# A change to a kernel

A Trainium2 kernel in raw Bass. Each change is traced through the code before it is run; then its result is given, and at the end why.

## The inputs

From the reference program:

~~~python
kernel_name = 'mk_metaformer_d1_conv_nhwc256_r4_212c16'
~~~

The reference program's inputs, by name, type and shape:

~~~text
x: float32 [8, 16, 16, 64]
L0_conv_w_in: float32 [64, 64]
L0_conv_b_in: float32 [64]
L0_conv_dw_kernel: float32 [3, 3, 1, 64]
L0_conv_dw_bias: float32 [64]
L0_conv_ln_gamma: float32 [64]
L0_conv_ln_beta: float32 [64]
L0_conv_w_off: float32 [64, 144]
L0_conv_b_off: float32 [144]
L0_conv_w_mask: float32 [64, 72]
L0_conv_b_mask: float32 [72]
L0_conv_w_out: float32 [64, 64]
L0_conv_b_out: float32 [64]
L0_ffn_Wr: float32 [64, 8]
L0_ffn_br: float32 [8]
L0_ffn_ln_g: float32 [8, 64]
L0_ffn_ln_b: float32 [8, 64]
L0_ffn_W1: float32 [8, 64, 256]
L0_ffn_b1: float32 [8, 256]
L0_ffn_W2: float32 [8, 256, 64]
L0_ffn_b2: float32 [8, 64]
~~~

## The kernel

This version passes the check below. Parts that the changes do not touch are left out, as marked.

~~~python
from contextlib import ExitStack
import concourse.bass as bass
from concourse import mybir
F32 = mybir.dt.float32
F16 = mybir.dt.float16
ALU = mybir.AluOpType
ACT = mybir.ActivationFunctionType
AX = mybir.AxisListType
P = 128
B, H, W, C = 8, 16, 16, 64
G, K2 = 8, 9
GC = C // G
Q = G // 2
S = G * K2
TILES = B * H * W // P
PAIRS = B // 2
TP = TILES // PAIRS
HW = H * W
CELLS, LOC = 4, 5
KC = H * CELLS
NV = GC * 2 * LOC
NP = Q * K2
TR = 4
NG = NP // TR
PB = 6
NBK = NP // PB
WC = 3
SC = S // WC
E, HID = 8, 256
HC = HID // P
HR = 4
DR = 3
W_SCALE = 2.0 ** 8
V_SCALE = 2.0 ** 6
Z_SCALE = 2.0 ** 8
W1_SCALE = 2.0 ** 6
X_SCALE = 2.0 ** 6
LINKS = 41
BR = 33
NR = 97
PE_AT = {"samples_t": 1, "project_out": 4, "router_t": 9, "router": 11, "experts_t": 12, "outputs_t": 28,
         "input_t": 4, "convolve": 8, "project_in": 7, "conv_t": 14, "offsets": 16,
         "expert_in": [18, 19, 20, 21, 22, 23, 24, 25] + [26, 27, 28, 29, 30, 31, 32, 33],
         "expert_out": [21, 21, 22, 23, 24, 25, 26, 27] + [30, 30, 31, 31, 32, 33, 34, 35],
         "bias_1": [3, 5, 7, 9]}
ACT_AT = {"samples_out": 2, "z_out": 10, "router_exp": 16, "zn_out": 13, "outputs_out": 27,
          "pad_image": 5, "block_diagonal": 8, "conv_gelu": 15, "tap_exp": 20, "hat_x_abs": 21, "hat_x": 21,
          "hidden": [20, 20, 21, 22, 23, 24, 25, 26] + [27, 28, 29, 30, 31, 32, 33, 34],
          "row_abs": [23, 25, 27, 30], "row_hat": [24, 26, 28, 31], "row_high": [24, 26, 29, 32],
          "w1_high": [9, 11, 13],
          "row_abs_0": [-1, -1, 4, 12], "row_hat_0": [-1, -1, 5, 13], "row_high_0": [-1, -1, 6, 14]}
DVE_AT = {"input_moments": 0, "input_norm": 2, "input_low": 4, "conv_moments": 5, "image_low": 7, "conv_norm": 8, "coordinates": 12,
          "cells": 13, "row_distance": [14, 15, 16, 17], "tap_weights": 18,
          "residual": 3, "inner_norm": 5, "zn_norm": 7, "zn_low": 9, "route": 9, "expert_weights": 11, "combine": 19,
          "row_distance_0": [-1, -1, -1, 3], "bias_1": [2, 3, 4, 6], "w1_scale": 6, "w1_low": 9}
POOL_AT = {"rstd0": 1, "rstd1": 5, "rstd2": 2, "rstd3": 4, "hat_low": [8, 9, 10, 11],
           "hat_low_0": [-1, 1, 3, 6]}
TAP_SUM_AT = [2, 3, 4, 5]
def first(i):
    return isinstance(i, int) and i == 0
def last(i):
    return isinstance(i, int) and i == PAIRS - 1
CI = {}
# ... lines 64 to 68 left out
NCONST = _at
def build(nc, x, affine, taps, biases, vectors, W1, b1, W2, b2, table, out):
    x_d = x.rearrange("b h w c -> (b h w) c").rearrange("(t p) c -> p t c", p=P)
    out_d = out.rearrange("b h w c -> (b h w) c").rearrange("(t p) c -> p t c", p=P)
    with ExitStack() as ctx:
        def sb(name, shape, dtype=F32):
            return ctx.enter_context(nc.sbuf_tensor(name, shape, dtype))
        def bank(name):
            return ctx.enter_context(nc.psum_tensor(name, [P, 512], F32))
        def sem(name):
            return ctx.enter_context(nc.semaphore(name))
        const = sb("const", [P, NCONST])
        x_tok = sb("x_tok", [P, TILES, C])
        aff = sb("aff", [C + 1, 2 * C + 3 * S + E])
        w_in_s = aff[0:C, 0:C]
# ... lines 84 to 88 left out
        w_in_high = sb("w_in_high", [P, C], F16)
        w_in_low = sb("w_in_low", [C, C], F16)
# ... lines 91 to 104 left out
        before = const[:, CI["before"][0]:CI["before"][1]]
# ... lines 106 to 110 left out
        vbase = [const[:, CI["vbase"][0] + h * S:CI["vbase"][0] + (h + 1) * S]
                 .rearrange("p (q k g) -> p q k g", q=Q, g=2) for h in range(2)]
# ... lines 113 to 120 left out
        xn = sb("xn", [P, TP, C])
# ... lines 122 to 178 left out
        ga_ps = [bank(f"ga_ps{r}") for r in range(2)]
        m_ps = [bank(f"m_ps{r}") for r in range(4)]
        s_x = sem("s_x")
        s_tab = sem("s_tab")
        s_wa = sem("s_wa")
        s_wd = sem("s_wd")
        s_set = sem("s_set")
        s_zero = sem("s_zero")
        s_full = sem("s_full")
        s_dwd = sem("s_dwd")
# ... lines 189 to 197 left out
        s_xn = sem("s_xn")
# ... lines 199 to 217 left out
        s_hat = sem("s_hat")
        s_hlo = sem("s_hlo")
        s_vlo = sem("s_vlo")
        s_ysb = sem("s_ysb")
        s_yt = sem("s_yt")
        s_oneh = sem("s_oneh")
        s_wx = sem("s_wx")
# ... lines 225 to 247 left out
        s_y_rd = sem("s_y_rd")
        s_out = sem("s_out")
        s_st_out = sem("s_st_out")
        N_X, N_TAB, N_WA, N_WD = 16, 16, 16 * 4, 16 * 4
        block = ctx.enter_context(nc.Block())
        @block.sync
        def _(sp):
            sp.dma_start(x_tok[:], x_d).then_inc(s_x, 16)
            sp.dma_start(const[:], table).then_inc(s_tab, 16)
            sp.dma_start(dw_bc.rearrange("p k c -> p (k c)"), taps.to_broadcast([P, K2 * C])).then_inc(s_wa, 16)
            sp.dma_start(aff[:], affine).then_inc(s_wa, 16)
            sp.dma_start(vec[:], vectors).then_inc(s_wa, 16)
            sp.dma_start(bias_raw[:].rearrange("o n c -> o (n c)"), biases).then_inc(s_wa, 16)
            sp.dma_start(w1_raw, W1).then_inc(s_wd, 16)
            sp.dma_start(bias_1, b1).then_inc(s_wd, 16)
            sp.dma_start(w2_s[:].rearrange("p a c -> p (a c)"), W2).then_inc(s_wd, 16)
            sp.dma_start(b2_bc[:], b2.to_broadcast([P, E * C])).then_inc(s_wd, 16)
            with sp.Fori(0, B) as b:
                sp.wait_ge(s_out, b + 1)
                sp.dma_start(out_d[:, bass.ds(2 * b, 2), :], out_s[:, bass.ds(2 * b, 2), :]).then_inc(s_st_out, 16)
            sp.wait_ge(s_st_out, 16 * B)
        @block.gpsimd
        def _(pool):
# ... lines 271 to 274 left out
            pool.memset(inside[:, :, 0:1], 0.0).then_inc(s_zero, 1)
            pool.wait_ge(s_tab, N_TAB)
            pool.wait_ge(s_var[0], 1)
            pool.tensor_tensor(ln_rstd[0][:], ln_var[0][:], mhalf, ALU.pow).then_inc(s_rstd[0], 1)
# ... lines 279 to 288 left out
            def rstd(n, count):
                pool.wait_ge(s_var[n], count)
                pool.tensor_tensor(ln_rstd[n][:], ln_var[n][:], mhalf, ALU.pow).then_inc(s_rstd[n], 1)
            def hat_low(a, t):
                pool.wait_ge(s_haty, TP * a + t + 1)
                words = hat_part[:, bass.ds(a % 2, 1), t * (S * H):(t + 1) * (S * H), :]
                pool.tensor_tensor(words[:, :, :, 0].rearrange("p o n -> p (o n)"), dv[t % DR][:].rearrange("p s y -> p (s y)"),
                                   words[:, :, :, 1].rearrange("p o n -> p (o n)"), ALU.subtract).then_inc(s_hlo, 1)
            def body(j, has_a, has_d):
                for c in range(TP * WC):
                    if c % WC == 0:
                        pool.wait_ge(s_hlo, TP * j + c // WC + 1)
                    if c == 0:
                        pool.wait_ge(s_oneh, j + 1)
                    if c >= 2 or not first(j):
                        pool.wait_ge(s_tr, j * (TP * NG) + (c - 1) * (NG // WC))
                    pool.tensor_tensor(wk[c % 2][:],
                                       hat_y[:, bass.ds(j % 2, 1), c * SC:(c + 1) * SC, :].rearrange("p o s y -> p (o s) y")
                                       .unsqueeze(3).to_broadcast([P, SC, H, CELLS]),
                                       onehot[:, bass.ds(j % 2, 1), c * SC:(c + 1) * SC, :].rearrange("p o s y -> p (o s) y")
                                       .unsqueeze(2).to_broadcast([P, SC, H, CELLS]),
                                       ALU.mult).then_inc(s_wk, 1)
                    if c == POOL_AT["rstd0"] and has_a:
                        rstd(0, j + 2)
                    if c == POOL_AT["rstd2"] and has_d:
                        rstd(2, j)
                    if c == POOL_AT["rstd1"] and has_a:
                        rstd(1, j + 2)
                    if c == POOL_AT["rstd3"] and has_d:
                        rstd(3, j)
                    for t in range(TP):
                        if first(j) and c == POOL_AT["hat_low_0"][t]:
                            hat_low(0, t)
                        if has_a and c == POOL_AT["hat_low"][t]:
                            hat_low(j + 1, t)
# ... lines 324 to 332 left out
        def _(dve):
            chain = [0, 0]
            def link(ins):
                chain[1] += 1
                ins.then_inc(s_chain, 1)
                dve.wait_ge(s_chain, chain[0] + chain[1])
            def moments(n, src, eps, read=None):
                link(dve.tensor_reduce(ln_sum[n][:], src, axis=AX.X, op=ALU.add))
                link(dve.tensor_scalar(ln_mean[n][:], ln_sum[n][:], 1.0 / C, None, ALU.mult))
# ... lines 342 to 348 left out
                link(dve.tensor_reduce(ln_ss[n][:], ln_sq[:], axis=AX.X, op=ALU.add))
                dve.tensor_scalar(ln_var[n][:], ln_ss[n][:], 1.0 / C, eps, ALU.mult, ALU.add).then_inc(s_var[n], 1)
            def normalise(n, dst, count, done):
                dve.wait_ge(s_rstd[n], count)
                dve.tensor_tensor(dst, ln_xc[n][:], ln_rstd[n][:].unsqueeze(2).to_broadcast([P, TP, C]),
                                  ALU.mult).then_inc(done, 1)
            def input_moments(a):
                link(dve.tensor_copy(x_in[:], x_tok[:, bass.ds(a * TP, TP), :]))
                moments(0, x_in[:], 1e-6)
            def input_low(a):
                dve.wait_ge(s_xhi, a + 1)
                src = m_ps[0][0:C, :].rearrange("c (i y x) -> c i y x", i=2, y=H)
                for dx in range(3):
                    lo, hi = max(0, 1 - dx), min(W, W + 1 - dx)
                    ins = dve.tensor_tensor(xpad[C:P, dx, :, 1:H + 1, lo:hi], src[:, :, :, lo + dx - 1:hi + dx - 1],
                                            xpad[0:C, dx, :, 1:H + 1, lo:hi], ALU.subtract)
                ins.then_inc(s_xpad, 1)
            def conv_moments(a):
                dve.wait_ge(s_conv, a + 1)
                moments(1, m_ps[2][:, 0:TP * C].rearrange("p (t c) -> p t c", c=C), 1e-6 * X_SCALE ** 2, (s_conv_rd, a + 1))
            def om_tile(t):
                return m_ps[2 + t // 2][:, 256 * (t % 2):256 * (t % 2) + 3 * S]
            def image_low(a):
                dve.wait_ge(s_vblk, a + 1)
                for i in range(2):
                    for g in range(2):
                        src = m_ps[3 - 3 * i][g * KC:(g + 1) * KC, 0:LOC * C].rearrange("p (l q g c) -> p g q c l", l=LOC, q=Q, g=2)
                        lo, hi = (v[g * KC:(g + 1) * KC, bass.ds(2 * a + i, 1), :, :, g, :]
                                  .rearrange("p o q c l -> p (o q) c l") for v in (v_lo, v_hi))
                        ins = dve.tensor_tensor(lo, src[:, g, :, :, :], hi, ALU.subtract)
                ins.then_inc(s_vlo, 1)
            def coordinates(a):
                dve.wait_ge(s_om, a + 1)
                for t in range(TP):
                    off = om_tile(t)[:, 0:2 * S].rearrange("p (q g k o) -> p q k g o", q=Q, g=2, k=K2)
                    dve.tensor_tensor(u[:, t, :].rearrange("p (q k g) -> p q k g", q=Q, g=2), off[:, :, :, :, 0],
                                      ubase, ALU.add)
                    dve.tensor_tensor(v[:, t, :].rearrange("p (q k g) -> p q k g", q=Q, g=2), off[:, :, :, :, 1],
                                      vbase[t % 2], ALU.add)
                    ins = dve.tensor_reduce(mx[:, t, :], om_tile(t)[:, 2 * S:3 * S].rearrange("p (g k) -> p g k", k=K2),
                                            axis=AX.X, op=ALU.max)
                link(ins)
                for t in range(TP):
                    ins = dve.tensor_tensor(es[:, t, :].rearrange("p (q k g) -> p q k g", q=Q, g=2),
                                            om_tile(t)[:, 2 * S:3 * S].rearrange("p (q g k) -> p q k g", q=Q, g=2),
                                            mx[:, t, :].rearrange("p (q g) -> p q g", g=2).unsqueeze(2)
                                            .to_broadcast([P, Q, K2, 2]), ALU.subtract)
                ins.then_inc(s_es, 1)
            def cells(a):
                uf = u[:].rearrange("p t s -> p (t s)").unsqueeze(2)
                link(dve.tensor_tensor(past[:, :, 1:CELLS], uf.to_broadcast([P, TP * S, CELLS - 1]),
                                       thr.to_broadcast([P, TP * S, CELLS - 1]), ALU.is_ge))
                if not first(a):
                    dve.wait_ge(s_wk, (a - 1) * (TP * WC))
                dve.tensor_tensor(onehot[:, bass.ds(a % 2, 1), :, :].rearrange("p o s c -> p (o s) c"), past[:, :, 0:CELLS],
                                  past[:, :, 1:CELLS + 1], ALU.subtract).then_inc(s_oneh, 1)
                link(dve.tensor_reduce(cell[:], past[:, :, 1:CELLS], axis=AX.X, op=ALU.add))
                link(dve.scalar_tensor_tensor(uloc[:], cell[:], -4.0, u[:].rearrange("p t s -> p (t s)"),
                                              ALU.mult, ALU.add))
                dve.tensor_tensor(dl[:], uloc[:].unsqueeze(2).to_broadcast([P, TP * S, LOC]),
                                  loc.to_broadcast([P, TP * S, LOC]), ALU.subtract).then_inc(s_dl, 1)
            def row_distance(a, t):
                if t >= DR or not first(a):
                    dve.wait_ge(s_hlo, TP * a + (t - DR if t >= DR else 0) + (1 if t >= DR else 0))
                dve.tensor_tensor(dv[t % DR][:], v[:, t, :].unsqueeze(2).to_broadcast([P, S, H]),
                                  pix.to_broadcast([P, S, H]), ALU.subtract).then_inc(s_dv, 1)
            def tap_weights(a):
                dve.wait_ge(s_ex, a + 1)
                exv = ex[:].rearrange("p t (q k g) -> p (t q) k g", q=Q, g=2)
                link(dve.tensor_reduce(esum[:], exv.rearrange("p q k g -> p q g k"), axis=AX.X, op=ALU.add))
                link(dve.reciprocal(rsum[:], esum[:]))
                link(dve.tensor_tensor(mask.rearrange("p (q k g) -> p q k g", k=K2, g=2), exv,
                                       rsum[:].unsqueeze(2).to_broadcast([P, TP * Q, K2, 2]), ALU.mult))
                dve.wait_ge(s_hx, a + 1)
                dve.tensor_tensor(wx[:, bass.ds(a % 2, 1), :, :].rearrange("p o n (g l) -> p (o n g) l", l=LOC),
                                  dl[:], mask.unsqueeze(2).to_broadcast([P, TP * S, LOC]),
                                  ALU.mult).then_inc(s_wx, 1)
            def weigh(j, t, n):
                dve.wait_ge(s_ga, j * (TP * NG) + t * NG + -(-(n + 1) * PB // TR))
                dve.tensor_tensor(
                    prod[t % 2][:, n * PB:(n + 1) * PB, :, :],
                    ga_ps[n % 2][:, 0:PB * NV].rearrange("p (n c l) -> p n c l", n=PB, c=GC),
                    wx[:, bass.ds(j % 2, 1), t * NP + n * PB:t * NP + (n + 1) * PB, :].rearrange("p o n l -> p (o n) l")
                    .unsqueeze(2).to_broadcast([P, PB, GC, 2 * LOC]), ALU.mult).then_inc(s_ga_rd, 1)
            def tap_sum(j, t, q):
                dve.wait_ge(s_ga_rd, j * (TP * NBK) + t * NBK + TAP_SUM_AT[q] + 1)
                if t == 0 and q == 0 and not first(j):
                    dve.wait_ge(s_sT, j)
                ins = dve.tensor_reduce(
                    samp[:, t, 2 * q:2 * q + 2, :],
                    prod[t % 2][:, q * K2:(q + 1) * K2, :, :].rearrange("p k c (g l) -> p g c k l", g=2),
                    axis=AX.XY, op=ALU.add)
                if t == TP - 1 and q == Q - 1:
                    ins.then_inc(s_samp, 1)
            def add_bias_1(q):
                n = slice(q * 512, (q + 1) * 512)
                dve.wait_ge(s_lnb_ps, q + 1)
                dve.tensor_tensor(bias_1[:, n], m_ps[1][C:C + 1, :], bias_1[:, n], ALU.add).then_inc(s_bias, 1)
            def scale_w1():
                dve.wait_ge(s_lnb_ps, HR)
# ... lines 449 to 452 left out
            def low_w1():
# ... lines 454 to 456 left out
                dve.scalar_tensor_tensor(w1_low[NR - 1:NR, :], bias_1, W1_SCALE, w1_low[C:C + 1, :],
                                         ALU.mult, ALU.subtract).then_inc(s_w1, 1)
            def residual(d, weighed=None):
                dve.wait_ge(s_proj, d + 1)
                if last(d):
# ... lines 462 to 464 left out
                dve.tensor_tensor(x2[:], m_ps[1][:, 0:TP * C].rearrange("p (t c) -> p t c", c=C),
                                  x_tok[:, bass.ds(d * TP, TP), :], ALU.add).then_inc(s_x2, 1)
                dve.wait_ge(s_x2, d + 1)
                moments(2, x2[:], 1e-5)
            def inner_norm(d):
                normalise(2, z[:], d + 1, s_z)
                dve.wait_ge(s_z, d + 1)
                moments(3, z[:], 1e-5)
            def zn_low(d):
                dve.wait_ge(s_znt, d + 1)
                dve.scalar_tensor_tensor(zn_both[C:P, :], m_ps[0][0:C, :], Z_SCALE, zn_both[0:C, :],
                                         ALU.mult, ALU.subtract).then_inc(s_znl, 1)
            def route(d):
                dve.wait_ge(s_lg, d + 1)
                dve.tensor_copy(lg[:], m_ps[1][:, 0:TP * E].rearrange("p (t e) -> p t e", e=E)).then_inc(s_lg_rd, 1)
                dve.wait_ge(s_lg_rd, d + 1)
                link(dve.tensor_reduce(lmax[:], lg[:], axis=AX.X, op=ALU.max))
                dve.tensor_tensor(le[:], lg[:], lmax[:].unsqueeze(2).to_broadcast([P, TP, E]),
                                  ALU.subtract).then_inc(s_le, 1)
                for t in range(TP):
                    other = lg[:, t, :].unsqueeze(1).to_broadcast([P, E, E])
                    own = lg[:, t, :].unsqueeze(2).to_broadcast([P, E, E])
                    dve.tensor_tensor(cmp_gt[:, t, :, :], other, own, ALU.is_gt)
                    ins = dve.tensor_tensor(cmp_eq[:, t, :, :], other, own, ALU.is_equal)
                link(ins)
                link(dve.tensor_tensor(cmp_eq[:].rearrange("p t i j -> p t (i j)"), cmp_eq[:].rearrange("p t i j -> p t (i j)"),
                                       before.unsqueeze(1).to_broadcast([P, TP, E * E]), ALU.mult))
                dve.tensor_reduce(rank[:], cmp_gt[:], axis=AX.X, op=ALU.add)
                link(dve.tensor_reduce(rank_eq[:], cmp_eq[:], axis=AX.X, op=ALU.add))
                link(dve.tensor_tensor(rank[:], rank[:], rank_eq[:], ALU.add))
                link(dve.tensor_scalar(top[:], rank[:], 2.0, None, ALU.is_lt))
            def expert_weights(d):
                dve.wait_ge(s_lx, d + 1)
                link(dve.tensor_tensor(ptop[:], lx[:], top[:], ALU.mult))
                link(dve.tensor_reduce(psm[:], ptop[:], axis=AX.X, op=ALU.add))
                link(dve.reciprocal(prs[:], psm[:]))
                link(dve.tensor_tensor(wexp[:], ptop[:], prs[:].unsqueeze(2).to_broadcast([P, TP, E]), ALU.mult))
            def combine(d, i):
                dve.wait_ge(s_yt, 2 * d + i + 1)
                for t in range(2):
                    ins = dve.tensor_tensor(yb[:, t * E:(t + 1) * E, :],
                                            m_ps[2 + t][:, :].rearrange("p (e c) -> p e c", c=C),
                                            b2_bc[:].rearrange("p (e c) -> p e c", c=C), ALU.add)
                ins.then_inc(s_y_rd, 1)
                dve.wait_ge(s_y_rd, 2 * d + i + 1)
                wv = wexp[:, 2 * i:2 * i + 2, :].rearrange("p t e -> p (t e)").unsqueeze(2)
                link(dve.tensor_tensor(yb[:], yb[:],
                                       wv.to_broadcast([P, 2 * E, C]), ALU.mult))
                link(dve.tensor_reduce(ysum[:], yb[:].rearrange("p (t e) c -> p t c e", e=E), axis=AX.X, op=ALU.add))
                dve.tensor_tensor(out_s[:, bass.ds(d * TP + 2 * i, 2), :], ysum[:], x2[:, 2 * i:2 * i + 2, :], ALU.add).then_inc(s_out, 1)
            def body(j, has_a, has_d):
                dve.wait_ge(s_wx, j + 1)
                for m in range(TP * NBK):
                    if has_a:
                        if m == DVE_AT["input_moments"]:
                            input_moments(j + 1)
                        if m == DVE_AT["input_norm"]:
                            normalise(0, xn[:], j + 2, s_xn)
                        if m == DVE_AT["input_low"]:
                            input_low(j + 1)
                        if m == DVE_AT["conv_moments"]:
                            conv_moments(j + 1)
                        if m == DVE_AT["image_low"]:
                            image_low(j + 1)
                        if m == DVE_AT["conv_norm"]:
                            normalise(1, x1n[:], j + 2, s_x1n)
                        if m == DVE_AT["coordinates"]:
                            coordinates(j + 1)
                        if m == DVE_AT["cells"]:
                            cells(j + 1)
                        for t in range(TP):
                            if m == DVE_AT["row_distance"][t]:
                                row_distance(j + 1, t)
                            if first(j) and m == DVE_AT["row_distance_0"][t]:
                                row_distance(0, t)
                        if m == DVE_AT["tap_weights"]:
                            tap_weights(j + 1)
                    if has_d:
                        if m == DVE_AT["residual"]:
                            residual(j - 1, j * (TP * NBK) + m)
                        if m == DVE_AT["inner_norm"]:
                            inner_norm(j - 1)
                        if m == DVE_AT["zn_norm"]:
                            normalise(3, zn[:], j, s_zn)
                        if m == DVE_AT["zn_low"]:
                            zn_low(j - 1)
                        if m == DVE_AT["route"]:
                            route(j - 1)
                        if m == DVE_AT["expert_weights"]:
                            expert_weights(j - 1)
                        if m == DVE_AT["combine"]:
                            combine(j - 1, 0)
                    if first(j):
                        for q in range(HR):
                            if m == DVE_AT["bias_1"][q]:
                                add_bias_1(q)
                        if m == DVE_AT["w1_scale"]:
                            scale_w1()
                        if m == DVE_AT["w1_low"]:
                            low_w1()
                    weigh(j, m // NBK, m % NBK)
                    for q in range(Q):
                        if m % NBK == TAP_SUM_AT[q]:
                            tap_sum(j, m // NBK, q)
                if has_d:
                    combine(j - 1, 1)
            dve.wait_ge(s_x, N_X)
            input_moments(0)
            dve.wait_ge(s_tab, N_TAB)
            dve.wait_ge(s_wa, N_WA)
            dve.tensor_scalar(dw_h, dw_bc, X_SCALE, None, ALU.mult)
            dve.tensor_scalar(w_in_s, w_in_s, V_SCALE, None, ALU.mult)
            dve.tensor_scalar(bias_raw[:, 0, :], bias_raw[:, 0, :], X_SCALE, None, ALU.mult)
            link(dve.tensor_scalar(bias_raw[:, 1, :], bias_raw[:, 1, :], V_SCALE, None, ALU.mult))
            for half in range(2):
                rows = slice(half * C, (half + 1) * C)
                dve.tensor_tensor(dw_high[rows, :, :], ident[rows, rows].unsqueeze(1).to_broadcast([C, K2, C]),
                                  dw_h[rows, :, :], ALU.mult)
                dve.tensor_copy(w_in_high[rows, :], w_in_s)
            dve.wait_ge(s_zero, 1)
            link(dve.tensor_copy(bias[0:1, :, :], bias_raw[:]))
            dve.tensor_tensor(dw_l[0:C, :, :], ident[0:C, 0:C].unsqueeze(1).to_broadcast([C, K2, C]),
                              dw_h[0:C, :, :], ALU.mult)
            dve.tensor_tensor(w_in_low[:], w_in_s, w_in_high[0:C, :], ALU.subtract)
            link(dve.tensor_tensor(bias[BR - 1:BR, :, :], bias_raw[:], bias[0:1, :, :], ALU.subtract))
            dve.tensor_tensor(dw_low[:], dw_l[0:C, :, :], dw_high[0:C, :, :], ALU.subtract).then_inc(s_dwd, 1)
            normalise(0, xn[:], 1, s_xn)
            input_low(0)
            conv_moments(0)
            dve.wait_ge(s_zero, 2)
            image_low(0)
            normalise(1, x1n[:], 1, s_x1n)
            coordinates(0)
            row_distance(0, 0)
            cells(0)
            row_distance(0, 1)
            tap_weights(0)
            row_distance(0, 2)
            body(0, True, False)
            before_loop, chain[1] = chain[1], 0
            with dve.Fori(1, PAIRS - 1) as j:
                chain[0] = (j - 1) * LINKS + before_loop
# ... lines 607 to 613 left out
            zn_low(PAIRS - 1)
            route(PAIRS - 1)
            expert_weights(PAIRS - 1)
            combine(PAIRS - 1, 0)
            combine(PAIRS - 1, 1)
        @block.scalar
        def _(act):
            act.wait_ge(s_zero, 1)
            act.wait_ge(s_wa, N_WA)
            def pad_image(a):
                act.wait_ge(s_xnT, a + 1)
                if not first(a):
                    act.wait_ge(s_vps, a)
                    act.wait_ge(s_conv, a)
                src = m_ps[0][0:C, :].rearrange("c (i y x) -> c i y x", i=2, y=H)
                for dx in range(3):
                    lo, hi = max(0, 1 - dx), min(W, W + 1 - dx)
                    ins = act.copy(xpad[0:C, dx, :, 1:H + 1, lo:hi], src[:, :, :, lo + dx - 1:hi + dx - 1])
                ins.then_inc(s_xhi, 1)
            def block_diagonal(a):
                act.wait_ge(s_vps, a + 1)
                for i in range(2):
                    for g in range(2):
                        src = m_ps[3 - 3 * i][g * KC:(g + 1) * KC, 0:LOC * C].rearrange("p (l q g c) -> p g q c l", l=LOC, q=Q, g=2)
                        ins = act.copy(v_hi[g * KC:(g + 1) * KC, bass.ds(2 * a + i, 1), :, :, g, :]
                                       .rearrange("p o q c l -> p (o q) c l"), src[:, g, :, :, :])
                ins.then_inc(s_vblk, 1)
            def conv_gelu(a):
                act.wait_ge(s_x1nT, a + 1)
                act.activation(x1_t[0:C, :], m_ps[0][0:C, :], ACT.Gelu, bias=bet, scale=gam).then_inc(s_x1t, 1)
            def tap_exp(a):
                act.wait_ge(s_es, a + 1)
                act.activation(ex[:], es[:], ACT.Exp).then_inc(s_ex, 1)
            def hat_x_abs(a):
                act.wait_ge(s_dl, a + 1)
                act.activation(dl[:], dl[:], ACT.Abs).then_inc(s_absl, 1)
            def hat_x(a):
                act.wait_ge(s_absl, a + 1)
                act.activation(dl[:], dl[:], ACT.Relu, bias=1.0 / (W_SCALE * V_SCALE), scale=-1.0 / (W_SCALE * V_SCALE)).then_inc(s_hx, 1)
            def row_abs(a, t):
                act.wait_ge(s_dv, a * TP + t + 1)
                act.activation(dv[t % DR][:], dv[t % DR][:], ACT.Abs).then_inc(s_absv, 1)
            def row_hat(a, t):
                act.wait_ge(s_absv, a * TP + t + 1)
                act.activation(dv[t % DR][:], dv[t % DR][:], ACT.Relu, bias=W_SCALE, scale=-W_SCALE).then_inc(s_hat, 1)
            def row_high(a, t):
                act.wait_ge(s_hat, a * TP + t + 1)
                if t == 0 and not first(a):
                    act.wait_ge(s_wk, (a - 1) * (TP * WC))
                act.copy(hat_part[:, bass.ds(a % 2, 1), t * (S * H):(t + 1) * (S * H), 1].rearrange("p o n -> p (o n)"),
                         dv[t % DR][:].rearrange("p s y -> p (s y)")).then_inc(s_haty, 1)
            def samples_out(d):
                act.wait_ge(s_sT, d + 1)
                act.copy(samp_t[0:C, :], m_ps[1][0:C, :]).then_inc(s_st, 1)
            def z_out(d):
                act.wait_ge(s_zT, d + 1)
                act.copy(z_t[0:C, :], m_ps[1][0:C, :]).then_inc(s_zt, 1)
            def zn_out(d):
                act.wait_ge(s_znT, d + 1)
                act.activation(zn_high[0:C, :], m_ps[0][0:C, :], ACT.Copy, scale=Z_SCALE)
                act.activation(zn_both[0:C, :], m_ps[0][0:C, :], ACT.Copy, scale=Z_SCALE).then_inc(s_znt, 1)
            def router_exp(d):
                act.wait_ge(s_le, d + 1)
                act.activation(lx[:], le[:], ACT.Exp).then_inc(s_lx, 1)
            def hidden(d, n):
                act.wait_ge(s_h, d * (2 * E) + n + 1)
                if n >= HR or last(d):
                    act.wait_ge(s_y_mm, d * (2 * E) + n - HR + 1)
                act.activation(h_t[n % HR][:].rearrange("p a n -> p (a n)"), m_ps[n % 2][:, :], ACT.Gelu,
                               scale=1.0 / (W1_SCALE * Z_SCALE)).then_inc(s_ht, 1)
            def high_w1(n):
                if n < 2:
                    act.wait_ge(s_w1s, 1)
                    act.copy(w1_high[n * C:(n + 1) * C, :], w1_raw).then_inc(s_w1h, 1)
                else:
                    act.wait_ge(s_bias, HR)
                    act.activation(w1_low[C:C + 1, :], bias_1, ACT.Copy, scale=W1_SCALE).then_inc(s_w1h, 1)
            def outputs_out(d, i):
                act.wait_ge(s_y_mm, d * (2 * E) + (i + 1) * E)
                if i == 1 or last(d):
                    act.wait_ge(s_yt, 2 * d + i)
                for b in range(2):
                    ins = act.copy(y_sb[:, 2 * b:2 * b + 2, :].rearrange("p e n -> p (e n)"), m_ps[2 + b][:, :])
                ins.then_inc(s_ysb, 1)
            def body(j, has_a, has_d):
                for n in range(TP * NG):
                    act.wait_ge(s_tr, j * (TP * NG) + n + 1)
                    if n >= 3 or not first(j):
                        act.wait_ge(s_ga, j * (TP * NG) + n - 2)
                    act.copy(wk_t[n % 3][:], tr_ps[n % 2][:, :].rearrange("p (n m) -> p n m", n=TR)).then_inc(s_wkt, 1)
                    if has_d:
                        if n == ACT_AT["samples_out"]:
                            samples_out(j - 1)
                        if n == ACT_AT["z_out"]:
                            z_out(j - 1)
                        if n == ACT_AT["router_exp"]:
                            router_exp(j - 1)
                        if n == ACT_AT["zn_out"]:
                            zn_out(j - 1)
                    if has_a:
                        if n == ACT_AT["pad_image"]:
                            pad_image(j + 1)
                        if n == ACT_AT["block_diagonal"]:
                            block_diagonal(j + 1)
                        if n == ACT_AT["conv_gelu"]:
                            conv_gelu(j + 1)
                        if n == ACT_AT["tap_exp"]:
                            tap_exp(j + 1)
                        if n == ACT_AT["hat_x_abs"]:
                            hat_x_abs(j + 1)
                        if n == ACT_AT["hat_x"]:
                            hat_x(j + 1)
                        for t in range(TP):
                            if first(j) and n == ACT_AT["row_abs_0"][t]:
                                row_abs(0, t)
                            if first(j) and n == ACT_AT["row_hat_0"][t]:
                                row_hat(0, t)
                            if first(j) and n == ACT_AT["row_high_0"][t]:
                                row_high(0, t)
                            if n == ACT_AT["row_abs"][t]:
                                row_abs(j + 1, t)
                            if n == ACT_AT["row_hat"][t]:
                                row_hat(j + 1, t)
                            if n == ACT_AT["row_high"][t]:
                                row_high(j + 1, t)
                    if first(j):
                        for i in range(3):
                            if n == ACT_AT["w1_high"][i]:
                                high_w1(i)
                    if has_d:
                        for unit in range(2 * E):
                            if n == ACT_AT["hidden"][unit]:
                                hidden(j - 1, unit)
                        if n == ACT_AT["outputs_out"]:
                            outputs_out(j - 1, 0)
                if has_d:
                    outputs_out(j - 1, 1)
            pad_image(0)
            act.wait_ge(s_zero, 2)
            block_diagonal(0)
            conv_gelu(0)
            tap_exp(0)
            row_abs(0, 0)
            row_hat(0, 0)
            row_high(0, 0)
            hat_x_abs(0)
            hat_x(0)
            row_abs(0, 1)
            row_hat(0, 1)
# ... lines 763 to 777 left out
        def _(pe):
            pe.wait_ge(s_tab, N_TAB)
            pe.wait_ge(s_wa, N_WA)
            pe.wait_ge(s_dwd, 1)
            def transposes(src, dst):
                for t in range(TP):
                    if t == 0:
                        ins = pe.transpose(dst[:, 0:P], src[:, 0:2, :].rearrange("p t c -> p (t c)"), ident)
                    else:
                        ins = pe.transpose(dst[0:C, t * P:(t + 1) * P], src[:, t, :], ident)
                return ins
            def input_t(a):
                pe.wait_ge(s_xn, a + 1)
                transposes(xn, m_ps[0]).then_inc(s_xnT, 1)
            def convolve(a):
                pe.wait_ge(s_xpad, a + 1)
                for t in range(TP):
                    y0 = (t % 2) * (H // 2)
                    acc = m_ps[2][:, t * C:(t + 1) * C]
                    for k in range(K2):
                        dy, dx = k // 3, k % 3
                        px = xpad[:, dx, t // 2, y0 + dy:y0 + dy + H // 2, :].rearrange("c y x -> c (y x)")
                        pe.matmul(acc, px, dw_high[:, k, :], start=(k == 0), stop=False)
                        pe.matmul(acc, px[0:C, :], dw_low[:, k, :], start=False, stop=False)
                    ins = pe.matmul(acc, ones[:], bias[:, 0, :], start=False, stop=True)
                ins.then_inc(s_conv, 1)
            def project_in(a):
                pe.wait_ge(s_xpad, a + 1)
                for i in range(2):
                    for l in range(LOC):
                        px = xpad[:, min(l, 1), i, 1:H + 1, :].rearrange("c y x -> c (y x)")[:, max(l - 1, 0)::CELLS]
                        there = (ones[:, 0:KC] if l else inside[:].rearrange("r y x -> r (y x)"))
                        for g in range(2):
                            acc = m_ps[3 - 3 * i][g * KC:(g + 1) * KC, l * C:(l + 1) * C]
                            pe.matmul(acc, px, w_in_high[:], start=True, stop=False)
                            pe.matmul(acc, px[0:C, :], w_in_low[:], start=False, stop=False)
                            ins = pe.matmul(acc, there, bias[:, 1, :], start=False, stop=True)
                ins.then_inc(s_vps, 1)
            def conv_t(a, d=None):
                if d is not None:
                    pe.wait_ge(s_znl, d + 1)
                pe.wait_ge(s_x1n, a + 1)
                pe.wait_ge(s_vlo, a + 1)
                transposes(x1n, m_ps[0]).then_inc(s_x1nT, 1)
# ... lines 822 to 884 left out
            def expert_in(d, n):
                if n == 0:
                    pe.wait_ge(s_znl, d + 1)
                if n == 1:
                    pe.wait_ge(s_lg_rd, d + 1)
                if n >= 2:
                    pe.wait_ge(s_ht, d * (2 * E) + n - 1)
                i, e = n // E, n % E
                for a in range(HC):
                    c0 = e * HID + a * P
                    pe.matmul(m_ps[n % 2][:, a * 2 * P:(a + 1) * 2 * P], w1_high[:, c0:c0 + P],
                              zn_both[:, i * 2 * P:(i + 1) * 2 * P], start=True, stop=False)
                    ins = pe.matmul(m_ps[n % 2][:, a * 2 * P:(a + 1) * 2 * P], w1_low[:, c0:c0 + P],
                                    zn_high[:, i * 2 * P:(i + 1) * 2 * P], start=False, stop=True)
                ins.then_inc(s_h, 1)
            def expert_out(d, n, last_es):
                i, e = n // E, n % E
                pe.wait_ge(s_ht, d * (2 * E) + n + 1)
                if n == 0:
                    pe.wait_ge(s_es, last_es)
                if n == E:
                    pe.wait_ge(s_y_rd, 2 * d + 1)
                rows, c0 = (e % 2) * C, (e // 2 % 2) * 2 * P
                for a in range(HC):
                    ins = pe.matmul(m_ps[2 + e // 4][rows:rows + C, c0:c0 + 2 * P], w2_s[:, e * HC + a, :],
                                    h_t[n % HR][:, a, :], start=(a == 0), stop=(a == HC - 1))
                ins.then_inc(s_y_mm, 1)
            def outputs_t(d, i):
                pe.wait_ge(s_ysb, 2 * d + i + 1)
                for t in range(2):
                    for e in range(E // 2):
                        ins = pe.transpose(m_ps[2 + t][:, e * P:(e + 1) * P], y_sb[:, e, t * P:(t + 1) * P], ident)
                ins.then_inc(s_yt, 1)
            def body(j, has_a, has_d):
                for n in range(TP * NG):
                    transpose_weights(j, n)
                    if n > 0:
                        gather(j, n - 1)
                    elif not first(j):
                        gather(j - 1, TP * NG - 1)
                    if has_d:
                        if n == PE_AT["samples_t"]:
                            samples_t(j - 1)
                        if n == PE_AT["project_out"]:
                            project_out(j - 1)
                        if n == PE_AT["router_t"]:
                            router_t(j - 1)
                        if n == PE_AT["router"]:
                            router(j - 1)
                        if n == PE_AT["experts_t"]:
                            experts_t(j - 1, j + 2 if has_a else PAIRS)
                    if first(j):
                        for q in range(HR):
                            if n == PE_AT["bias_1"][q]:
                                bias_product(q)
                    if has_a:
                        if n == PE_AT["input_t"]:
                            input_t(j + 1)
                        if n == PE_AT["convolve"]:
                            convolve(j + 1)
                        if n == PE_AT["project_in"]:
                            project_in(j + 1)
                        if n == PE_AT["conv_t"]:
                            conv_t(j + 1, j - 1 if has_d else None)
                        if n == PE_AT["offsets"]:
                            offsets(j + 1)
                    if has_d:
                        for unit in range(2 * E):
                            if n == PE_AT["expert_in"][unit]:
                                expert_in(j - 1, unit)
                            if n == PE_AT["expert_out"][unit]:
                                expert_out(j - 1, unit, j + 2 if has_a else PAIRS)
                        if n == PE_AT["outputs_t"]:
                            outputs_t(j - 1, 0)
                if has_d:
                    outputs_t(j - 1, 1)
            input_t(0)
            convolve(0)
            project_in(0)
            conv_t(0)
            pe.wait_ge(s_zero, 2)
# ... lines 966 to 1022 left out
def kernel(**inputs):
# ... lines 1024 to 1029 left out
    for name, a in layout(inputs).items():
        a = _np.ascontiguousarray(a)
        arrays[f"in_{name}"] = a
        args.append(nc.dram_tensor(f"in_{name}", a.shape, _mybir.dt.from_np(a.dtype), kind="ExternalInput").ap())
    args.append(nc.dram_tensor("out_dram", (B, H, W, C), F32, kind="ExternalOutput").ap())
# ... lines 1035 to 1038 left out
~~~

## The check

Each version is built for the chip and then run in the instruction-level simulator with its race detector on. The run must end, and the outputs must be finite and agree with the reference within bounds. A version can fail by a data race, a semaphore race, a deadlock, NaN or inf, wrong values, a read of memory that it has not written, or a refusal by the build. The simulator fills memory that was never written with NaN and refuses most reads of bytes that still belong to an earlier tile. The race detector takes semaphore waits and drains, with what follows from them, as order. Queue order serves between TensorE's matmuls and transposes, except in the row-tile case below; on another engine it does not order a compute instruction's write after an earlier compute instruction's read, whatever the distance. It also counts as data races, when nothing orders them, two engines on one PSUM bank and 32-partition quadrant, reads included; two matmuls from different row tiles of one tiling mode into one bank and quadrant; and two Pool instructions in which different Q7 cores both read or both write the same 16 partitions, the cores being counted from each operand's start partition. A wait on an engine's compute instruction covers its earlier compute instructions. Most reads of SBUF or PSUM bytes last written under another tensor's name are refused, padding included.

## Change 1, to the kernel above

~~~diff
--- before.py
+++ after.py
@@ -38,20 +38,20 @@
 LINKS = 41
 BR = 33
 NR = 97
-PE_AT = {"samples_t": 1, "project_out": 4, "router_t": 9, "router": 11, "experts_t": 12, "outputs_t": 28,
+PE_AT = {"samples_t": 1, "project_out": 4, "router_t": 9, "router": 11, "experts_t": 12, "outputs_t": [28, 35],
          "input_t": 4, "convolve": 8, "project_in": 7, "conv_t": 14, "offsets": 16,
          "expert_in": [18, 19, 20, 21, 22, 23, 24, 25] + [26, 27, 28, 29, 30, 31, 32, 33],
          "expert_out": [21, 21, 22, 23, 24, 25, 26, 27] + [30, 30, 31, 31, 32, 33, 34, 35],
          "bias_1": [3, 5, 7, 9]}
-ACT_AT = {"samples_out": 2, "z_out": 10, "router_exp": 16, "zn_out": 13, "outputs_out": 27,
+ACT_AT = {"samples_out": 2, "z_out": 10, "router_exp": 16, "zn_out": 13, "outputs_out": [27, 35],
           "pad_image": 5, "block_diagonal": 8, "conv_gelu": 15, "tap_exp": 20, "hat_x_abs": 21, "hat_x": 21,
           "hidden": [20, 20, 21, 22, 23, 24, 25, 26] + [27, 28, 29, 30, 31, 32, 33, 34],
           "row_abs": [23, 25, 27, 30], "row_hat": [24, 26, 28, 31], "row_high": [24, 26, 29, 32],
           "w1_high": [9, 11, 13],
           "row_abs_0": [-1, -1, 4, 12], "row_hat_0": [-1, -1, 5, 13], "row_high_0": [-1, -1, 6, 14]}
 DVE_AT = {"input_moments": 0, "input_norm": 2, "input_low": 4, "conv_moments": 5, "image_low": 7, "conv_norm": 8, "coordinates": 12,
-          "cells": 13, "row_distance": [14, 15, 16, 17], "tap_weights": 18,
-          "residual": 3, "inner_norm": 5, "zn_norm": 7, "zn_low": 9, "route": 9, "expert_weights": 11, "combine": 19,
+          "one_hots": 13, "distances": 14, "row_distance": [14, 15, 16, 17], "tap_weights": 18,
+          "residual": 3, "inner_norm": 5, "zn_norm": 7, "zn_low": 9, "route": 9, "expert_weights": 11, "outputs_in": [19, 23], "combine": [20, 23],
           "row_distance_0": [-1, -1, -1, 3], "bias_1": [2, 3, 4, 6], "w1_scale": 6, "w1_low": 9}
 POOL_AT = {"rstd0": 1, "rstd1": 5, "rstd2": 2, "rstd3": 4, "hat_low": [8, 9, 10, 11],
            "hat_low_0": [-1, 1, 3, 6]}
@@ -218,6 +218,7 @@
         s_hat = sem("s_hat")
         s_hlo = sem("s_hlo")
         s_vlo = sem("s_vlo")
+        s_win = sem("s_win")
         s_ysb = sem("s_ysb")
         s_yt = sem("s_yt")
         s_oneh = sem("s_oneh")
@@ -248,16 +249,17 @@
         s_y_rd = sem("s_y_rd")
         s_out = sem("s_out")
         s_st_out = sem("s_st_out")
-        N_X, N_TAB, N_WA, N_WD = 16, 16, 16 * 4, 16 * 4
+        N_X, N_TAB, N_WA, N_WD = 32, 16, 16 * 4, 16 * 4
         block = ctx.enter_context(nc.Block())
         @block.sync
         def _(sp):
-            sp.dma_start(x_tok[:], x_d).then_inc(s_x, 16)
+            sp.dma_start(x_tok[:, 0:TP, :], x_d[:, 0:TP, :]).then_inc(s_x, 16)
             sp.dma_start(const[:], table).then_inc(s_tab, 16)
             sp.dma_start(dw_bc.rearrange("p k c -> p (k c)"), taps.to_broadcast([P, K2 * C])).then_inc(s_wa, 16)
             sp.dma_start(aff[:], affine).then_inc(s_wa, 16)
             sp.dma_start(vec[:], vectors).then_inc(s_wa, 16)
             sp.dma_start(bias_raw[:].rearrange("o n c -> o (n c)"), biases).then_inc(s_wa, 16)
+            sp.dma_start(x_tok[:, TP:TILES, :], x_d[:, TP:TILES, :]).then_inc(s_x, 16)
             sp.dma_start(w1_raw, W1).then_inc(s_wd, 16)
             sp.dma_start(bias_1, b1).then_inc(s_wd, 16)
             sp.dma_start(w2_s[:].rearrange("p a c -> p (a c)"), W2).then_inc(s_wd, 16)
@@ -381,10 +383,15 @@
                 dve.wait_ge(s_om, a + 1)
                 for t in range(TP):
                     off = om_tile(t)[:, 0:2 * S].rearrange("p (q g k o) -> p q k g o", q=Q, g=2, k=K2)
+                    ins = dve.tensor_tensor(v[:, t, :].rearrange("p (q k g) -> p q k g", q=Q, g=2), off[:, :, :, :, 1],
+                                            vbase[t % 2], ALU.add)
+                if first(a):
+                    link(ins)
+                    row_distance(a, 0)
+                for t in range(TP):
+                    off = om_tile(t)[:, 0:2 * S].rearrange("p (q g k o) -> p q k g o", q=Q, g=2, k=K2)
                     dve.tensor_tensor(u[:, t, :].rearrange("p (q k g) -> p q k g", q=Q, g=2), off[:, :, :, :, 0],
                                       ubase, ALU.add)
-                    dve.tensor_tensor(v[:, t, :].rearrange("p (q k g) -> p q k g", q=Q, g=2), off[:, :, :, :, 1],
-                                      vbase[t % 2], ALU.add)
                     ins = dve.tensor_reduce(mx[:, t, :], om_tile(t)[:, 2 * S:3 * S].rearrange("p (g k) -> p g k", k=K2),
                                             axis=AX.X, op=ALU.max)
                 link(ins)
@@ -394,7 +401,7 @@
                                             mx[:, t, :].rearrange("p (q g) -> p q g", g=2).unsqueeze(2)
                                             .to_broadcast([P, Q, K2, 2]), ALU.subtract)
                 ins.then_inc(s_es, 1)
-            def cells(a):
+            def one_hots(a):
                 uf = u[:].rearrange("p t s -> p (t s)").unsqueeze(2)
                 link(dve.tensor_tensor(past[:, :, 1:CELLS], uf.to_broadcast([P, TP * S, CELLS - 1]),
                                        thr.to_broadcast([P, TP * S, CELLS - 1]), ALU.is_ge))
@@ -402,6 +409,7 @@
                     dve.wait_ge(s_wk, (a - 1) * (TP * WC))
                 dve.tensor_tensor(onehot[:, bass.ds(a % 2, 1), :, :].rearrange("p o s c -> p (o s) c"), past[:, :, 0:CELLS],
                                   past[:, :, 1:CELLS + 1], ALU.subtract).then_inc(s_oneh, 1)
+            def distances(a):
                 link(dve.tensor_reduce(cell[:], past[:, :, 1:CELLS], axis=AX.X, op=ALU.add))
                 link(dve.scalar_tensor_tensor(uloc[:], cell[:], -4.0, u[:].rearrange("p t s -> p (t s)"),
                                               ALU.mult, ALU.add))
@@ -499,13 +507,14 @@
                 link(dve.tensor_reduce(psm[:], ptop[:], axis=AX.X, op=ALU.add))
                 link(dve.reciprocal(prs[:], psm[:]))
                 link(dve.tensor_tensor(wexp[:], ptop[:], prs[:].unsqueeze(2).to_broadcast([P, TP, E]), ALU.mult))
-            def combine(d, i):
+            def outputs_in(d, i):
                 dve.wait_ge(s_yt, 2 * d + i + 1)
                 for t in range(2):
                     ins = dve.tensor_tensor(yb[:, t * E:(t + 1) * E, :],
                                             m_ps[2 + t][:, :].rearrange("p (e c) -> p e c", c=C),
                                             b2_bc[:].rearrange("p (e c) -> p e c", c=C), ALU.add)
                 ins.then_inc(s_y_rd, 1)
+            def combine(d, i):
                 dve.wait_ge(s_y_rd, 2 * d + i + 1)
                 wv = wexp[:, 2 * i:2 * i + 2, :].rearrange("p t e -> p (t e)").unsqueeze(2)
                 link(dve.tensor_tensor(yb[:], yb[:],
@@ -530,8 +539,10 @@
                             normalise(1, x1n[:], j + 2, s_x1n)
                         if m == DVE_AT["coordinates"]:
                             coordinates(j + 1)
-                        if m == DVE_AT["cells"]:
-                            cells(j + 1)
+                        if m == DVE_AT["one_hots"]:
+                            one_hots(j + 1)
+                        if m == DVE_AT["distances"]:
+                            distances(j + 1)
                         for t in range(TP):
                             if m == DVE_AT["row_distance"][t]:
                                 row_distance(j + 1, t)
@@ -552,7 +563,9 @@
                             route(j - 1)
                         if m == DVE_AT["expert_weights"]:
                             expert_weights(j - 1)
-                        if m == DVE_AT["combine"]:
+                        if m == DVE_AT["outputs_in"][0]:
+                            outputs_in(j - 1, 0)
+                        if m == DVE_AT["combine"][0]:
                             combine(j - 1, 0)
                     if first(j):
                         for q in range(HR):
@@ -566,40 +579,42 @@
                     for q in range(Q):
                         if m % NBK == TAP_SUM_AT[q]:
                             tap_sum(j, m // NBK, q)
-                if has_d:
-                    combine(j - 1, 1)
-            dve.wait_ge(s_x, N_X)
+                    if has_d and m == DVE_AT["outputs_in"][1]:
+                        outputs_in(j - 1, 1)
+                    if has_d and m == DVE_AT["combine"][1]:
+                        combine(j - 1, 1)
+            dve.wait_ge(s_x, N_X // 2)
             input_moments(0)
             dve.wait_ge(s_tab, N_TAB)
             dve.wait_ge(s_wa, N_WA)
             dve.tensor_scalar(dw_h, dw_bc, X_SCALE, None, ALU.mult)
-            dve.tensor_scalar(w_in_s, w_in_s, V_SCALE, None, ALU.mult)
             dve.tensor_scalar(bias_raw[:, 0, :], bias_raw[:, 0, :], X_SCALE, None, ALU.mult)
             link(dve.tensor_scalar(bias_raw[:, 1, :], bias_raw[:, 1, :], V_SCALE, None, ALU.mult))
             for half in range(2):
                 rows = slice(half * C, (half + 1) * C)
                 dve.tensor_tensor(dw_high[rows, :, :], ident[rows, rows].unsqueeze(1).to_broadcast([C, K2, C]),
                                   dw_h[rows, :, :], ALU.mult)
-                dve.tensor_copy(w_in_high[rows, :], w_in_s)
             dve.wait_ge(s_zero, 1)
             link(dve.tensor_copy(bias[0:1, :, :], bias_raw[:]))
             dve.tensor_tensor(dw_l[0:C, :, :], ident[0:C, 0:C].unsqueeze(1).to_broadcast([C, K2, C]),
                               dw_h[0:C, :, :], ALU.mult)
-            dve.tensor_tensor(w_in_low[:], w_in_s, w_in_high[0:C, :], ALU.subtract)
+            normalise(0, xn[:], 1, s_xn)
+            dve.wait_ge(s_win, 1)
+            dve.scalar_tensor_tensor(w_in_low[:], w_in_s, V_SCALE, w_in_high[0:C, :], ALU.mult, ALU.subtract)
             link(dve.tensor_tensor(bias[BR - 1:BR, :, :], bias_raw[:], bias[0:1, :, :], ALU.subtract))
             dve.tensor_tensor(dw_low[:], dw_l[0:C, :, :], dw_high[0:C, :, :], ALU.subtract).then_inc(s_dwd, 1)
-            normalise(0, xn[:], 1, s_xn)
             input_low(0)
             conv_moments(0)
             dve.wait_ge(s_zero, 2)
             image_low(0)
             normalise(1, x1n[:], 1, s_x1n)
             coordinates(0)
-            row_distance(0, 0)
-            cells(0)
+            one_hots(0)
+            distances(0)
             row_distance(0, 1)
             tap_weights(0)
             row_distance(0, 2)
+            dve.wait_ge(s_x, N_X)
             body(0, True, False)
             before_loop, chain[1] = chain[1], 0
             with dve.Fori(1, PAIRS - 1) as j:
@@ -614,12 +629,16 @@
             zn_low(PAIRS - 1)
             route(PAIRS - 1)
             expert_weights(PAIRS - 1)
-            combine(PAIRS - 1, 0)
-            combine(PAIRS - 1, 1)
+            for i in range(2):
+                outputs_in(PAIRS - 1, i)
+                combine(PAIRS - 1, i)
         @block.scalar
         def _(act):
+            act.wait_ge(s_wa, N_WA)
+            for half in range(2):
+                ins = act.activation(w_in_high[half * C:(half + 1) * C, :], w_in_s, ACT.Copy, scale=V_SCALE)
+            ins.then_inc(s_win, 1)
             act.wait_ge(s_zero, 1)
-            act.wait_ge(s_wa, N_WA)
             def pad_image(a):
                 act.wait_ge(s_xnT, a + 1)
                 if not first(a):
@@ -744,18 +763,17 @@
                         for unit in range(2 * E):
                             if n == ACT_AT["hidden"][unit]:
                                 hidden(j - 1, unit)
-                        if n == ACT_AT["outputs_out"]:
-                            outputs_out(j - 1, 0)
-                if has_d:
-                    outputs_out(j - 1, 1)
+                        for i in range(2):
+                            if n == ACT_AT["outputs_out"][i]:
+                                outputs_out(j - 1, i)
             pad_image(0)
             act.wait_ge(s_zero, 2)
             block_diagonal(0)
             conv_gelu(0)
-            tap_exp(0)
             row_abs(0, 0)
             row_hat(0, 0)
             row_high(0, 0)
+            tap_exp(0)
             hat_x_abs(0)
             hat_x(0)
             row_abs(0, 1)
@@ -778,7 +796,6 @@
         def _(pe):
             pe.wait_ge(s_tab, N_TAB)
             pe.wait_ge(s_wa, N_WA)
-            pe.wait_ge(s_dwd, 1)
             def transposes(src, dst):
                 for t in range(TP):
                     if t == 0:
@@ -954,11 +971,11 @@
                                 expert_in(j - 1, unit)
                             if n == PE_AT["expert_out"][unit]:
                                 expert_out(j - 1, unit, j + 2 if has_a else PAIRS)
-                        if n == PE_AT["outputs_t"]:
-                            outputs_t(j - 1, 0)
-                if has_d:
-                    outputs_t(j - 1, 1)
+                        for i in range(2):
+                            if n == PE_AT["outputs_t"][i]:
+                                outputs_t(j - 1, i)
             input_t(0)
+            pe.wait_ge(s_dwd, 1)
             convolve(0)
             project_in(0)
             conv_t(0)
~~~

### Trace

1. The hunks in order.
   - `PE_AT`, `ACT_AT`, `DVE_AT`: "outputs_t" and "outputs_out" become lists; "cells" becomes "one_hots" and "distances"; "outputs_in" is added.
   - New semaphore `s_win`.
   - `N_X` goes from 16 to 32, and the `x_tok` load becomes two DMAs on `s_x`.
   - `coordinates`: all `v` sums first; for the first pair a link and `row_distance(a, 0)`; then `u` and `mx`.
   - `cells` and `combine` are each split in two.
   - DVE body: the new names, with the second half of the outputs at m = 23.
   - DVE preamble: wait `s_x` at `N_X // 2`; the in-place scaling of `w_in_s` and the copies into `w_in_high` go; `w_in_low` becomes a `scalar_tensor_tensor`; `normalise` moves up; a full `s_x` wait comes before `body(0, ...)`.
   - ACT writes `w_in_high`; `tap_exp(0)` moves after `row_high(0, 0)`.
   - PE: the wait on `s_dwd` moves below `input_t(0)`.

2. Slots of the lists. `NG = 36 // 4 = 9`, so `TP * NG = 36` and n = 35 is the last trip. `NBK = 6`, so `TP * NBK = 24` and m = 23 is the last. `outputs_t(j - 1, 1)` and `outputs_out(j - 1, 1)` at 35 follow `expert_out` and `hidden` of that trip, the place they had after the loop. The DVE's second `outputs_in` stands after the last `weigh` and `tap_sum`, again its old place. No new wait order arises.

3. Splitting `combine`. `outputs_in(d, 0)` at m = 19 increments `s_y_rd`; `combine` at m = 20 waits for `2 * d + 1`. Between them run `weigh` and `tap_sum`, which touch neither `yb` nor `wexp`. For i = 1, does the write of `yb` meet the earlier reduction's read? That reduction is a `link`, so its completion was waited for. `s_yt`, `s_ysb` and `s_y_mm` counts are unchanged. Closed.

4. Does `LINKS = 41` still fit? `cells` had three links: `past`, `cell`, `uloc`. The split leaves one in `one_hots` and two in `distances`. The extra link in `coordinates` runs only under `first(a)`, with a = 0 in the preamble, where `chain[1]` is counted in Python and carried into `before_loop`. In `body(0, ...)` a is 1, and in the `Fori` a is not an int. The loop count stays.

5. `distances` at m = 14 reads `past` from `one_hots` at m = 13. The first 'link' covers that write, and `onehot` only reads `past`. Between them at m = 13 is a `weigh`. At m = 14 `distances` precedes `row_distance(j + 1, 0)`, which reads `v`, finished since m = 12 (later links cover it). Closed.

6. `coordinates(0)`: `link(ins)` on the last `v` sum waits for all four, since a wait covers earlier instructions of the engine. `row_distance(0, 0)` with t = 0 and first then waits on nothing, writes `dv[0]` and raises `s_dv` to 1. It needs no `u`. The old separate call is removed, so `s_dv` is still raised once for it. ACT now does `row_abs(0, 0)`, `row_hat`, `row_high`, then `tap_exp(0)`; `s_dv` = 1 comes before `s_es` = 1 on DVE, so no cycle.

7. `w_in_high`. ACT waits `s_wa` at 64, the total of four DMAs, then writes rows 0:64 and 64:128 from `w_in_s`, scaled by 64, F16 in SBUF; legal. `s_win` goes to 1 on the second. DVE waits `s_win` at 1, then computes `w_in_s * 64 - w_in_high[0:C]`, the same low part as before, since multiplying by a power of two is exact. Both inputs start at partition 0. PE reads both in `project_in(0)` after `s_dwd` at 1, which DVE raises after its `s_win` wait. No printed line still wants `w_in_s` scaled.

8. DVE preamble order. `dw_h` is followed by the link on `bias_raw`, which covers it. `dw_l` is followed by the link on `bias` row 32 before `dw_low`. `normalise(0, xn[:], 1, s_xn)` waits `s_rstd[0]`; Pool raises that after `s_tab` and `s_var[0]`, neither of which depends on what follows. PE's `input_t(0)` reads `xn` after `s_xn` and `ident` after `s_tab`; it needs nothing from `s_dwd`. `convolve(0)` still comes after that wait. Closed.

9. The split load. Issued on one queue with no wait between:
   `sp.dma_start(x_tok[:, 0:TP, :], x_d[:, 0:TP, :]).then_inc(s_x, 16)`
   and, five DMAs later,
   `sp.dma_start(x_tok[:, TP:TILES, :], x_d[:, TP:TILES, :]).then_inc(s_x, 16)`.
   The DVE wait is `dve.wait_ge(s_x, N_X // 2)`, that is 16 of an eventual 32. Can the 16 be made of increments other than the first DMA's?

10. SP nowhere waits before issuing the second load, so both can be in flight. The Trainium skill's page on DMA bandwidth and descriptors says a DMA's 16 is counted by engines that finish independently, and that with two DMAs in flight on one semaphore a wait for the first's share can pass before that DMA has fully landed. For instance 12 engines done with the first and 4 with the second give `s_x` = 16, while part of `x_tok[:, 0:4, :]` is missing. Same-queue issue is no answer, since that page denies completion in order per issuing engine. The five DMAs between carry `s_tab` and `s_wa`, and SP waits on none of them.

11. Does another wait close it? `input_moments(0)` follows the `s_x` wait at once; `s_tab` and `s_wa` are waited on only afterwards and concern other DMAs. So the wait at 16 is met by increments of two unordered DMAs. The passing code had one DMA on `s_x`; `s_wa` is waited for only at its total of 64 and `s_st_out` only at 16 * B, where every mixture ends in the same state. The later `dve.wait_ge(s_x, N_X)` is also a total, and sound for `input_moments(1)`.

12. Left-out lines (`moments`, `gather`, `residual` and others) are not needed for this finding. The remaining places closed. The fault is a wait on a partial count of a shared semaphore, at the start of the DVE stream and on every schedule unordered with the second load's increments. The consequent read of `x_tok` could also be called a data race, but the semaphore wait is met first. The forecast is a semaphore race on `s_x`.

Verdict before the run: it fails with a semaphore race (chance of passing: 5 in 100).

### Result

The version failed with a semaphore race.

~~~text
SemaphoreRace: DVE (I-492) waits for semaphore $100 s_x >= 16, which can be met by SP (I-52) (incremented it to 16) and also by SP (I-58) (incremented it to 32): on hardware the wait may pass after either.
~~~

## Trying a fix

Steps 9 to 11 found it: the message's I-492 is the DVE wait for `s_x` >= 16, and SP's I-52 and I-58 are the two `x_tok` loads, which raise it to 16 and 32. The second load needs its own semaphore, so each wait counts one DMA's full 16.

~~~diff
--- before.py
+++ after.py
@@ -180,4 +180,5 @@
         m_ps = [bank(f"m_ps{r}") for r in range(4)]
         s_x = sem("s_x")
+        s_x_rest = sem("s_x_rest")
         s_tab = sem("s_tab")
         s_wa = sem("s_wa")
@@ -250,5 +251,5 @@
         s_out = sem("s_out")
         s_st_out = sem("s_st_out")
-        N_X, N_TAB, N_WA, N_WD = 32, 16, 16 * 4, 16 * 4
+        N_X, N_TAB, N_WA, N_WD = 16, 16, 16 * 4, 16 * 4
         block = ctx.enter_context(nc.Block())
         @block.sync
@@ -260,5 +261,5 @@
             sp.dma_start(vec[:], vectors).then_inc(s_wa, 16)
             sp.dma_start(bias_raw[:].rearrange("o n c -> o (n c)"), biases).then_inc(s_wa, 16)
-            sp.dma_start(x_tok[:, TP:TILES, :], x_d[:, TP:TILES, :]).then_inc(s_x, 16)
+            sp.dma_start(x_tok[:, TP:TILES, :], x_d[:, TP:TILES, :]).then_inc(s_x_rest, 16)
             sp.dma_start(w1_raw, W1).then_inc(s_wd, 16)
             sp.dma_start(bias_1, b1).then_inc(s_wd, 16)
@@ -584,5 +585,5 @@
                     if has_d and m == DVE_AT["combine"][1]:
                         combine(j - 1, 1)
-            dve.wait_ge(s_x, N_X // 2)
+            dve.wait_ge(s_x, N_X)
             input_moments(0)
             dve.wait_ge(s_tab, N_TAB)
@@ -615,5 +616,5 @@
             tap_weights(0)
             row_distance(0, 2)
-            dve.wait_ge(s_x, N_X)
+            dve.wait_ge(s_x_rest, N_X)
             body(0, True, False)
             before_loop, chain[1] = chain[1], 0
~~~

Each of `s_x` and `s_x_rest` now has one DMA and one total, 16, so no mixture of increments can meet either wait. `input_moments(0)` reads only the first `TP` tiles, and `body(0, True, False)` starts after the rest has landed. One semaphore more should fit. The remaining risk is a second fault hidden behind this early one, or a left-out line that waits on `s_x`; the other hunks recount cleanly, so passing is likely. Chance of passing: 88 in 100.

The patched version passed the check.

The run confirms that the semaphore race is gone and that no second fault stood behind it in the simulator; the patched version was not run on a chip. The patch cures the fault: the two loads still have no wait between them, and `input_moments(0)` still waits for the first `TP` tiles alone. It gives up no part of the change and costs one semaphore. The other hunks passed together with it; no run tested one of them alone.

## Why change 1 failed

The rule, for a semaphore that only DMAs raise, is that an increment which a wait for at least a count did not count is safe only when it is ordered after the wait, or after the increments that the wait counted. The second load's increments were ordered after neither. That engines finish independently, and not in order of issue, comes from the Trainium skill's page on DMA. A chip can be harmed too: the same page reports stale partitions in this pattern on trn2. This kernel on a chip: not run. Before the change a single DMA on `s_x` protected these lines.

The trace in hindsight. The forecast before the run was right. Steps 9 to 11 decided it.

Three steps hold a false detail, and none of them bears on the verdict. Step 2 has `outputs_out(j - 1, 1)` follow the `hidden` of trip 35, but the last slot of "hidden" is 34, so it follows the `hidden` of the trip before. Step 3 has `weigh` and `tap_sum` run between `outputs_in` at m = 19 and `combine` at m = 20, but 19 % 6 = 1 is not in `TAP_SUM_AT`, so only a `weigh` runs there. Step 9 says the second load comes "five DMAs later"; the printed queue has const, taps, affine, vectors and biases between, so it is the sixth after the first. Step 10's "five DMAs between" is right.

The patched version keeps the splits, list slots, ACT write of `w_in_high` and the moved waits, so the closings of steps 2 to 8 stand in the simulator. Step 4 did not recount the 41, as parts of `moments` and `residual` are left out; it compared the links before and after the change. The trace named no second fault, and the run of the patched version showed none.

To carry over. When one load is split into several DMAs on the same semaphore, check each wait below the total: a partial count says which DMA landed only when the later DMA's increments are ordered after that wait, or after the increments that the wait counts, as when the issuer waits for the earlier DMA's full count before it issues the later one.
